# Attention score, exponential and weighting stages: interleaved head-pair layout, one PSUM slot for half-width groups, column-tiled score matmuls

A Trainium2 kernel in raw Bass, reviewed for correctness before it was run.

## The reference

~~~python
import numpy as np
import jax
import jax.numpy as jnp
def _softmax(x, axis=-1):
    return jax.nn.softmax(x, axis=axis)
def _gelu(x):
    return jax.nn.gelu(x, approximate=True)
def _silu(x):
    return jax.nn.silu(x)
def _sigmoid(x):
    return jax.nn.sigmoid(x)
def _layernorm(x, axis=-1, eps=1e-05):
    m = jnp.mean(x, axis=axis, keepdims=True)
    v = jnp.var(x, axis=axis, keepdims=True)
    return (x - m) / jnp.sqrt(v + eps)
def _scatter_add(tgt, idx, src, axis=0):
    return tgt.at[idx].add(src)
def _segment_sum(src, seg, n):
    return jax.ops.segment_sum(src, seg, n)
kernel_name = 'mk_macaron_d1_jaxref_r8_d968ab'
def setup_inputs(seed: int=0):
    np.random.seed(seed)
    _w = jnp.asarray
    def _L0_attn_setup():
        import jax, jax.numpy as jnp
        import numpy as np
        D_MODEL = 128
        N_HEADS = 4
        N_KV_HEADS = 2
        HEAD_DIM = D_MODEL // N_HEADS
        N_REP = N_HEADS // N_KV_HEADS
        EPS_RMS = 1e-06
        EPS_NORM = 1e-12
        def _rmsnorm(x, w):
            var = jnp.mean(jnp.square(x), axis=-1, keepdims=True)
            return x * jax.lax.rsqrt(var + EPS_RMS) * w
        def _l2norm(x):
            n = jnp.sqrt(jnp.sum(jnp.square(x), axis=-1, keepdims=True))
            return x / jnp.maximum(n, EPS_NORM)
        key = jax.random.key(seed)
        ks = jax.random.split(key, 8)
        B, L = (2, 512)
        s = 0.02
        return {'x': jax.random.normal(ks[0], (B, L, D_MODEL), dtype=jnp.float32), 'norm_w': jnp.ones((D_MODEL,), dtype=jnp.float32), 'Wq': jax.random.normal(ks[1], (D_MODEL, N_HEADS * HEAD_DIM), dtype=jnp.float32) * s, 'Wk': jax.random.normal(ks[2], (D_MODEL, N_KV_HEADS * HEAD_DIM), dtype=jnp.float32) * s, 'Wv': jax.random.normal(ks[3], (D_MODEL, N_KV_HEADS * HEAD_DIM), dtype=jnp.float32) * s, 'Wo': jax.random.normal(ks[4], (N_HEADS * HEAD_DIM, D_MODEL), dtype=jnp.float32) * s, 'gate': jnp.asarray(0.1, dtype=jnp.float32), 'log_temperature': jnp.asarray(np.log(10.0), dtype=jnp.float32)}
    _L0_attn_in = _L0_attn_setup()
    def _L0_ffn_setup():
        import jax, jax.numpy as jnp
        import numpy as np
        DIM = 128
        HIDDEN = 384
        SCALE = 1.0 / 127.0
        def _dequant(w_int, dtype):
            return w_int.astype(dtype) * jnp.asarray(SCALE, dtype)
        key = jax.random.key(seed)
        k_x, k_g, k_u, k_d = jax.random.split(key, 4)
        x = jax.random.normal(k_x, (4, 256, DIM), dtype=jnp.float32)
        w_gate = jax.random.randint(k_g, (HIDDEN, DIM), -127, 128, dtype=jnp.int32)
        w_up = jax.random.randint(k_u, (HIDDEN, DIM), -127, 128, dtype=jnp.int32)
        w_down = jax.random.randint(k_d, (DIM, HIDDEN), -127, 128, dtype=jnp.int32)
        return {'x': x, 'w_gate': w_gate, 'w_up': w_up, 'w_down': w_down}
    _L0_ffn_in = _L0_ffn_setup()
    _d = {'L0_attn_x': _L0_attn_in['x'], 'L0_attn_norm_w': _L0_attn_in['norm_w'], 'L0_attn_Wq': _L0_attn_in['Wq'], 'L0_attn_Wk': _L0_attn_in['Wk'], 'L0_attn_Wv': _L0_attn_in['Wv'], 'L0_attn_Wo': _L0_attn_in['Wo'], 'L0_attn_gate': _L0_attn_in['gate'], 'L0_attn_log_temperature': _L0_attn_in['log_temperature'], 'L0_ffn_w_gate': _L0_ffn_in['w_gate'], 'L0_ffn_w_up': _L0_ffn_in['w_up'], 'L0_ffn_w_down': _L0_ffn_in['w_down']}
    _x0 = _d['L0_attn_x']
    _d['L0_attn_x'] = jax.random.normal(jax.random.fold_in(jax.random.key(seed), 1), (8, 1024, 128), dtype=_x0.dtype)
    del _x0
    return _d
def reference(L0_attn_x, L0_attn_norm_w, L0_attn_Wq, L0_attn_Wk, L0_attn_Wv, L0_attn_Wo, L0_attn_gate, L0_attn_log_temperature, L0_ffn_w_gate, L0_ffn_w_up, L0_ffn_w_down):
    def _L0_attn_ref(x, norm_w, Wq, Wk, Wv, Wo, gate, log_temperature):
        import jax, jax.numpy as jnp
        import numpy as np
        D_MODEL = 128
        N_HEADS = 4
        N_KV_HEADS = 2
        HEAD_DIM = D_MODEL // N_HEADS
        N_REP = N_HEADS // N_KV_HEADS
        EPS_RMS = 1e-06
        EPS_NORM = 1e-12
        def _rmsnorm(x, w):
            var = jnp.mean(jnp.square(x), axis=-1, keepdims=True)
            return x * jax.lax.rsqrt(var + EPS_RMS) * w
        def _l2norm(x):
            n = jnp.sqrt(jnp.sum(jnp.square(x), axis=-1, keepdims=True))
            return x / jnp.maximum(n, EPS_NORM)
        B, L, D = x.shape
        h = _rmsnorm(x, norm_w)
        q = (h @ Wq).reshape(B, L, N_HEADS, HEAD_DIM).transpose(0, 2, 1, 3)
        k = (h @ Wk).reshape(B, L, N_KV_HEADS, HEAD_DIM).transpose(0, 2, 1, 3)
        v = (h @ Wv).reshape(B, L, N_KV_HEADS, HEAD_DIM).transpose(0, 2, 1, 3)
        if N_REP > 1:
            k = jnp.repeat(k, N_REP, axis=1)
            v = jnp.repeat(v, N_REP, axis=1)
        q = _l2norm(q)
        k = _l2norm(k)
        scale = jnp.exp(log_temperature)
        attn = jnp.einsum('bhqd,bhkd->bhqk', q, k) * scale
        causal = jnp.tril(jnp.ones((L, L), dtype=bool))
        attn = jnp.where(causal, attn, -jnp.inf)
        attn = jax.nn.softmax(attn, axis=-1)
        out = jnp.einsum('bhqk,bhkd->bhqd', attn, v).transpose(0, 2, 1, 3).reshape(B, L, D)
        out = out @ Wo
        return x + gate * out
    def _L0_ffn_ref(x, w_gate, w_up, w_down):
        import jax, jax.numpy as jnp
        import numpy as np
        DIM = 128
        HIDDEN = 384
        SCALE = 1.0 / 127.0
        def _dequant(w_int, dtype):
            return w_int.astype(dtype) * jnp.asarray(SCALE, dtype)
        wg = _dequant(w_gate, x.dtype)
        wu = _dequant(w_up, x.dtype)
        wd = _dequant(w_down, x.dtype)
        gate = jnp.einsum('bsd,hd->bsh', x, wg)
        up = jnp.einsum('bsd,hd->bsh', x, wu)
        h = jax.nn.silu(gate) * up
        return jnp.einsum('bsh,dh->bsd', h, wd)
    x = L0_attn_x
    x = x + 0.5 * _L0_ffn_ref(_layernorm(x, axis=-1), L0_ffn_w_gate, L0_ffn_w_up, L0_ffn_w_down)
    x = x + _L0_attn_ref(_layernorm(x, axis=-1), L0_attn_norm_w, L0_attn_Wq, L0_attn_Wk, L0_attn_Wv, L0_attn_Wo, L0_attn_gate, L0_attn_log_temperature)
    x = x + 0.5 * _L0_ffn_ref(_layernorm(x, axis=-1), L0_ffn_w_gate, L0_ffn_w_up, L0_ffn_w_down)
    return x
_drawn_inputs = setup_inputs
def setup_inputs(seed=0):
    import zlib
    import numpy as np
    out = dict(_drawn_inputs(seed))
    spreads = {'L0_attn_norm_w': (1.0, 0.6)}
    factors = {'L0_attn_Wq': 64.0, 'L0_attn_Wk': 64.0, 'L0_attn_Wv': 64.0, 'L0_attn_Wo': 64.0}
    for name, (base, spread) in spreads.items():
        noise = np.random.default_rng([zlib.crc32(name.encode()), seed]).standard_normal(out[name].shape)
        drawn = base * np.exp(spread * noise) if base else spread * noise
        out[name] = jnp.asarray(drawn.astype(out[name].dtype))
    for name, factor in factors.items():
        out[name] = (out[name] * factor).astype(out[name].dtype)
    return out
~~~

## The kernel before

This version passed the check below.

Parts that the change does not touch are left out, as marked.

~~~python
import concourse.bass as bass
from concourse import mybir
from contextlib import ExitStack
dt = mybir.dt
ALU = mybir.AluOpType
ACT = mybir.ActivationFunctionType
AXX = mybir.AxisListType.X
def macaron_kernel(nc, x, norm_w, wq, wk, wv, wo, gate, log_temp, w_gate, w_up, w_down, out):
    f32, f16, bf16, i32 = dt.float32, dt.float16, dt.bfloat16, dt.int32
    P = 128
    B, L, D = x.shape
    HID = w_gate.shape[0]
    NJ = HID // P
    DQ, DK = wq.shape[1], wk.shape[1]
    HD = 32
    NH, NKV = DQ // HD, DK // HD
    NQK = NH + NKV
    TPC = 4
    CH = TPC * P
    NT = B * L // P
    NC = NT // TPC
    TPB = L // P
    QCS = L // CH
    LN_EPS, RMS_EPS, L2_MIN = 1e-5, 1e-6, 1e-12
    QSCALE = 64.0
    HOT = 32.0
    MASKED = -3e38
# ... lines 28 to 30 left out
    with ctx:
        def sb(name, shape, d=f32):
            return ctx.enter_context(nc.sbuf_tensor(name, shape, d))
        def sem(name):
            return ctx.enter_context(nc.semaphore(name))
        X = sb("X", [P, NT, D])
# ... lines 37 to 48 left out
        WT = sb("WT", [P, 2, 3 * NJ, P], f16)
        qkvo = sb("qkvo", [P, DQ + 2 * DK + D])
        QKVO = sb("QKVO", [P, 2, DQ + 2 * DK + D], f16)
        NQKV = DQ + 2 * DK
# ... lines 53 to 70 left out
        MV = sb("MV", [P, NC, TPC, 2])
        RS, NB = [sb(n, [P, NC, TPC]) for n in ("RS", "NB")]
        NE = 10
        XN = [sb(f"XN{i}", [P, TPC, P]) for i in range(2)]
        XT = [sb(f"XT{i}", [P, 2, CH], f16) for i in range(2)]
        w_words = w_int.rearrange("p j n -> p (j n)")
        XS = [w_words[:, i * CH:(i + 1) * CH].bitcast(f16).rearrange("p (s t n) -> p s t n", s=2, t=TPC)
              for i in range(2)]
        NW = 1
        WD = sb("WD", [P, NW, P])
        SG = sb("SG", [P, NJ, CH])
        H = [sb(f"H{i}", [P, NJ, CH]) for i in range(2)]
        CUT = CH
        HH = [sb(f"HH{i}", [P, NJ * CH - CUT], f16) for i in range(2)]
        HL = [sb(f"HL{i}", [P, NJ * CH - CUT], f16) for i in range(2)]
        abns = sb("abns", [P, TPC, 6])
        AMV4 = sb("AMV", [P, 4, TPC, 2])
        AMV = [AMV4[:, i, :, :] for i in range(4)]
        AN = [sb(f"AN{i}", [P, TPC, P]) for i in range(2)]
        AS = [sb(f"AS{i}", [P, 2, TPC, P], f16) for i in range(2)]
        AXT = [sb(f"AXT{i}", [P, 2, CH], f16) for i in range(2)]
        RF4 = sb("RF", [P, 2, 4, TPC])
        FV, FT = [sb(n, [P, 2, 2, TPC]) for n in ("FV", "FT")]
        A4, B4 = [sb(n, [P, 4, TPC]) for n in ("A1", "B1")]
        rv, RMS = [[RF4[:, i, j, :] for j in range(4)] for i in range(2)]
        A1, B1 = [[v[:, j, :] for j in range(4)] for v in (A4, B4)]
        SQ = sb("SQ", [P, TPC, NQK * HD])
        SS2 = sb("SS", [P, 2, TPC, NQK])
        R2 = sb("R", [P, 2, TPC, NQK])
        RT = sb("RT", [P, 2, TPC, NQK])
        SS = [SS2[:, i, :, :] for i in range(2)]
        R = [R2[:, i, :, :] for i in range(2)]
        QN = [sb(f"QN{i}", [P, TPC, NQK, HD]) for i in range(2)]
        ST = [sb(f"ST{i}", [P, NQK, TPC, 4, HD], f16) for i in range(2)]
        QKT = [sb(f"QKT{i}", [P, QCS, NQK, CH], f16) for i in range(2)]
        V = [sb(f"V{i}", [P, TPB, NQKV]) for i in range(2)]
        PT = [sb(f"PT{i}", [P, NH, CH]) for i in range(2)]
        PVS = sb("PVS", [P, 2, CH])
        RD = sb("RD", [P, CH])
        MX = sb("MX", [P, 2, TPC, NH])
        MN = sb("MN", [P, TPC, NH])
        bridge = sb("bridge", [P, 1])
        ON = sb("ON", [P, CH])
        OH = sb("OH", [P, CH], f16)
        OL = sb("OL", [P, CH], f16)
        ps = ctx.enter_context(nc.psum_tensor("ps", [P, 8, CH], f32))
        bank = [ps[:, 2 * i:2 * i + 2, :] for i in range(4)]
        G, U = ps[:, 0:NJ, :], ps[:, NJ:2 * NJ, :]
        XP = bank[3][:, 0, :]
        DN = bank[3][:, 1, :].rearrange("p (t d) -> p t d", t=TPC)
        SCORES = bank[0:2]
        PVD = bank[2][:, :, :]
        MB = [bank[3][:, i, :] for i in range(2)]
        w_bank = [ps[:, 6, :], ps[:, 7, :], ps[:, 6, :], ps[:, 7, :], ps[:, 6, :]]
        w_parts = [(0, NJ), (NJ, 2 * NJ), (2 * NJ, 3 * NJ), (3 * NJ, 3 * NJ + 8), (3 * NJ + 8, 6 * NJ)]
        loads = [(0, 1), (1, 2)] + [(c, c + 2) for c in range(2, NC, 2)]
        s_xin = [sem(f"s_xin{i}") for i in range(len(loads))]
        s_w = [sem(f"s_w{i}") for i in range(3)]
# ... lines 129 to 136 left out
        (a_stat, a_rstd, a_coef, a_xn, a_y, a_xh, a_xl, a_sq, a_ss, a_inv, a_qn, a_hi, a_h2, a_lo, a_full,
         a_free, a_cp, a_s, a_exp, a_pv, a_pvc, a_rd, a_on, a_oh, a_ol, a_mx, a_last) = [sem("a_" + n) for n in (
            "stat", "rstd", "coef", "xn", "y", "xh", "xl", "sq", "ss", "inv", "qn", "hi", "h2", "lo",
            "full", "free", "cp", "s", "exp", "pv", "pvc", "rd", "on", "oh", "ol", "mx", "last")]
# ... lines 141 to 149 left out
        def drive(eng, step, n, head, tail):
# ... lines 151 to 155 left out
            for i in range(n - tail, n):
                step(i, i)
        def pipeline(eng, ops, early=(), after={}, loop=False, end=0):
            lo, hi = min(o for o, _ in ops), max(o for o, _ in ops)
            first, last = 8 - lo, NC - hi - 2 - end
            first += (last - first) % 2
            def step(k, c):
                for off, op in ops:
                    if 0 <= k + off < NC and (op, k + off) not in early:
                        op(k + off, c + off)
            def single(i):
                step(i, i)
                if i in after:
# ... lines 169 to 183 left out
        def tile(c, t):
            if isinstance(c, int):
                return X[:, c * TPC + t, :]
            return X[:, bass.ds(c * TPC + t, 1), :].rearrange("p t d -> p (t d)")
        def o_norm(e, m, first=False):
            e.wait_ge(a_pvc, 2 * m + 2)
            if not first:
# ... lines 191 to 194 left out
        def last_pv_out(e):
            e.wait_ge(a_pv, B * NG)
            e.wait_ge(a_on, 2 * B - 1)
            for i in range(2):
                e.tensor_copy(PVS[:, i, :], PVD[:, i, :]).then_inc(a_pvc, 1)
        def last_norm(e):
            m = 2 * B - 1
# ... lines 202 to 358 left out
        def ffn_act(e, ph, only=None, between={}):
# ... lines 360 to 368 left out
            def x_hi(k, c):
                g = c + NC * ph
                e.wait_ge(s_xn, g + 1)
                if k >= 2 or ph:
                    e.wait_ge(d_f[k % 2], (g - k % 2) * 8)
                if ph and k == 3:
                    e.wait_ge(s_xl, g)
                e.activation(XS[k % 2][:, 0, :, :], XN[k % 2][:, :, :], ACT.Copy).then_inc(s_xh, 1)
            def silu(k, c):
                g = c + NC * ph
                e.wait_ge(s_gate, g + 1)
                if k >= 1 or ph:
                    e.wait_ge(s_h, g)
                e.activation(SG[:, :, :], G, ACT.Silu, scale=k_silu[:, 0:1]).then_inc(s_silu, 1)
# ... lines 383 to 397 left out
                         (0, h_hi)],
                     early)
        def ffn_pe(e, ph, low, only=None, after={}, banks_read=None):
            def products(k, w, out, bank_free=lambda j: None):
                passes = [(0, 0), (0, 1)] + [(1, 0)] * low
                for j in range(NJ):
                    bank_free(j)
                    for a, (wp, xp) in enumerate(passes):
                        i = e.matmul(out[:, j, :], WT[:, wp, w * NJ + j, :], XT[k % 2][:, xp, :],
                                     start=a == 0, stop=a == len(passes) - 1)
                return i
            def gate_(k, c):
                g = c + NC * ph
                e.wait_ge(d_f[k % 2], (g - k % 2) * 8 + 16)
                if k >= 1 or ph:
                    e.wait_ge(s_silu, g)
                if ph == 0 and k == 0:
                    e.wait_ge(s_wt, 1)
                    if low:
                        e.wait_ge(s_wtl, 3)
                if ph and k == 0:
                    e.wait_ge(a_exp, 2 * NG * B)
                products(k, 0, G).then_inc(s_gate, 1)
            def up(k, c):
                g = c + NC * ph
                if k >= 1 or ph:
                    e.wait_ge(s_h, g)
                if ph == 0 and k == 0:
                    e.wait_ge(s_wt, 2)
                def sums_copied(j):
                    if ph and k == 0 and j:
                        e.wait_ge(a_pvc, 4 * B - 2 + j)
                products(k, 1, U, sums_copied).then_inc(s_up, 1)
                if ph and k == NC - 1:
                    down_of(k - 2, c - 2)
            def down(k, c):
                if not (ph and k == NC - 3):
                    down_of(k, c)
            def down_of(k, c):
                g = c + NC * ph
                e.wait_ge(s_h, g + 1)
                if ph and k == 0:
                    banks_read()
                if ph and k == NC - 2:
                    e.wait_ge(a_last, 2)
                elif ph and k == NC - 1:
                    e.wait_ge(s_res, g - 1)
                elif k >= 1 or ph:
                    e.wait_ge(s_res, g)
                dn = XP.rearrange("p (t d) -> p t d", t=TPC) if ph and k == NC - 2 else DN
                if ph == 0 and k == 0:
                    e.wait_ge(s_wtl, 1)
                    e.wait_ge(s_wd, 1)
                full = [(t, j) for j in range(NW) for t in range(TPC) if j * CH + t * P < CUT]
                split = [(t, j) for j in range(NJ) for t in range(TPC) if j * CH + t * P >= CUT]
                for n, (t, j) in enumerate(full):
                    e.matmul(dn[:, t, :], H[k % 2][:, j, t * P:(t + 1) * P], WD[:, j, :],
                             start=n == 0, stop=False, skip_group_check=True)
                for hp, wp in [(0, 0), (0, 1)][:1 + low] + [(1, 0)]:
                    if hp and ph and k == NC - 1:
                        e.wait_ge(s_hl_last, 1)
                    elif hp:
                        e.wait_ge(s_hl, g + 1)
                    elif not wp:
                        e.wait_ge(s_hh, g + 1)
                    for t, j in split:
                        o = j * CH + t * P - CUT
                        i = e.matmul(dn[:, t, :], (HH, HL)[hp][k % 2][:, o:o + P],
                                     WT[:, wp, 2 * NJ + j, :], start=False, stop=hp == 1,
                                     skip_group_check=True)
                i.then_inc(s_dn, 1)
# ... lines 469 to 481 left out
            pipeline(e, [(1, gate_), (-1, down), (0, last_wo), (1, up)], early, after, True, 0 if ph else 2)
        def project(e, dst, ts=range(TPC)):
            for t in ts:
                for a, (o_, wp) in enumerate([(OH, 0), (OL, 0), (OH, 1)]):
                    i_ = e.matmul(dst[:, t * P:(t + 1) * P], o_[:, t * P:(t + 1) * P],
                                  QKVO[:, wp, NQKV:], start=a == 0, stop=a == 2)
            return i_
        def row_groups(qc):
            d = TPC * qc
            return [[(i, 0, CH)] for i in range(d + 1)] + \
                [[(d + 1, 0, 3 * P), (d + 3, 3 * P, P)], [(d + 2, 0, 2 * P)]]
        groups = [(qc, tiles_) for qc in range(QCS) for tiles_ in row_groups(qc)]
        NG = len(groups)
        G0 = len(row_groups(0))
        USES = {0: [("qkv", 0, 0), ("qkv", 0, 1)], 1: [("qkv", 1, 0), ("qkv", 1, 1)],
                2: [("wo", 1)], 7: [("rows", 0)], 9: [("wo", 0), ("rows", 1)]}
        MOVED = {0: [], 1: [], 2: USES[0], 3: USES[1]}
        FIRST = [("qkv", h, c) for h in range(2) for c in range(2)] + [("rows", 0)]
        LATE = [("rows", 1)]
        def row_uses(half):
            return [("m", half, h, t, kb) for h in range(NH) for t in range(TPC)
                    for kb in range(half + 1)]
        def bank_uses(shift):
            def planned(us):
                return [v for u in us
                        for v in ([u] if u[0] != "rows" else row_uses(u[1]) if shift else [])]
            def uses_in(k, g):
                us = MOVED.get(g, USES.get(g, [])) if k == 0 else USES.get(g, [])
                return planned([u for u in us if not (u[0] != "wo" and k == B - 1)
                                and not (u == ("wo", 1) and k == 0)])
            seq = [(None, u) for u in planned(FIRST) + planned(LATE)] + \
                  [(k, u) for k in range(B) for g in range(NG) for u in uses_in(k, g)]
            reads = {a_cp: 0, a_free: 0}
            USE = {}
            for n, (k, u) in enumerate(seq):
                s = a_cp if u[0] == "qkv" else a_free
                reads[s] += 1
                USE[k, u] = (n, s, reads[s])
            in_batch = [u for g in range(NG) for u in uses_in(1, g)]
            PER = {a_cp: sum(u[0] == "qkv" for u in in_batch),
                   a_free: sum(u[0] != "qkv" for u in in_batch), a_full: len(in_batch)}
            def home(n):
                return XP if n < 4 else MB[n % 2]
            def at_batch(s, k, b, v):
                return v if k is None or isinstance(b, int) else v + (b - k) * PER[s]
            def await_full(e, k, b, u):
                n = USE[k, u][0]
                e.wait_ge(a_full, at_batch(a_full, k, b, n + 1))
                return home(n)
            def await_read(e, k, b, u):
                n, s, v = USE[k, u]
                e.wait_ge(s, at_batch(s, k, b, v))
            return uses_in, await_full, await_read, seq, USE, home
        def width(g):
            return sum(n for _, _, n in groups[g][1])
        def att_pe(e, shift, first=None, head=None):
            uses_in, _, await_read, seq, USE, home = bank_uses(shift)
            def scores(k, b, g, hp):
                qc, tiles_ = groups[g]
                G = b * NG + g
                if k * NG + g >= 1:
                    e.wait_ge(a_exp, 2 * G + hp - 1)
                if g == 0 and isinstance(b, int) and b == 0 and not shift:
                    if hp == 0:
                        e.wait_ge(d_k0, 16)
                        e.wait_ge(d_q0, 16)
                    else:
                        e.wait_ge(d_t[0], 16)
                elif hp == 0 and tiles_[0][0] == 0:
                    e.wait_ge((d_u if shift else d_t)[qc], b * 16 + 16)
                for i, o, n in tiles_:
                    for h in range(2):
                        i_ = e.matmul(SCORES[hp][:, h, o:o + n],
                                      QKT[k % 2][:, i // TPC, NH + hp, i % TPC * P:(i % TPC + 1) * P],
                                      QKT[k % 2][:, qc, 2 * hp + h, CH - n:CH], start=True, stop=True,
                                      skip_group_check=o > 0)
                    if i >= TPC * qc:
                        for h in range(2):
                            i_ = e.matmul(SCORES[hp][:, h, o:o + P], ident16[:, :], causal[:, :], start=False,
                                          stop=True, skip_group_check=True)
                i_.then_inc(a_s, 1)
            def weigh(k, b, g):
                qc, tiles_ = groups[g]
                G = b * NG + g
                e.wait_ge(a_exp, 2 * G + 2)
                again = tiles_[0][0] == 0 and k * QCS + qc >= 1
                if again:
                    e.wait_ge(a_pvc, 2 * (b * QCS + qc) - 1)
                for i, o, n in tiles_:
                    for h in range(NH):
                        v0 = DQ + DK + HD * (h // 2)
                        e.matmul(PVD[HD * h:HD * h + HD, 0, CH - n:CH], V[k % 2][:, i, v0:v0 + HD],
                                 PT[g % 2][:, h, o:o + n], start=i == 0, stop=i >= TPC * qc,
                                 skip_group_check=True)
                if again:
                    e.wait_ge(a_pvc, 2 * (b * QCS + qc))
                for i, o, n in tiles_:
                    for h in range(NH):
                        i_ = e.matmul(PVD[HD * h:HD * h + HD, 1, CH - n:CH], ones32[:, :],
                                      PT[g % 2][:, h, o:o + n], start=i == 0, stop=i >= TPC * qc,
                                      skip_group_check=True)
                i_.then_inc(a_pv, 1)
            def use(k, b, u):
                rb = 0 if k is None else b + 1 if u[0] != "wo" else b - u[1]
                n = USE[k, u][0]
                dst = home(n)
                if n == 0:
                    e.wait_ge(a_fac, 13)
                if 1 <= n < 4:
                    e.wait_ge(a_cp, n)
                if n >= 4:
                    pk, pu = seq[n - 2]
                    if k is None or isinstance(b, int):
                        await_read(e, pk, pk, pu)
                    else:
                        await_read(e, pk, b + (pk - k), pu)
                if u[0] == "qkv":
                    half = u[1]
                    e.wait_ge(d_x[half], rb * 16 + 16)
                    for t in range(2):
                        tt = 2 * u[2] + t
                        for a, (xp, wp) in enumerate([(0, 0), (1, 0), (0, 1)]):
                            i_ = e.matmul(dst[:, t * NQKV:(t + 1) * NQKV],
                                          AXT[half][:, xp, tt * P:(tt + 1) * P],
                                          QKVO[:, wp, 0:NQKV], start=a == 0, stop=a == 2)
                elif u[0] == "m":
                    half, h, t, kb = u[1:]
                    if (h, t, kb) == (0, 0, 0):
                        e.wait_ge(d_t[half], rb * 16 + 16)
                    kp = 0 if k is None else (k + 1) % 2
                    n_ = CH if kb < half else (t + 1) * P
                    i_ = e.matmul(dst[:, 0:n_], QKT[kp][:, half, h, t * P:(t + 1) * P],
                                  QKT[kp][:, kb, NH + h // 2, 0:n_], start=True, stop=True)
                    if kb == half:
                        i_ = e.matmul(dst[:, t * P:(t + 1) * P], causal[:, :], ident16[:, :],
                                      start=False, stop=True, skip_group_check=True)
                else:
                    e.wait_ge(a_ol, rb * 2 + u[1] + 1)
                    i_ = project(e, dst)
                i_.then_inc(a_full, 1)
            if first is not None:
                use(None, None, ("qkv",) + first)
# ... lines 624 to 632 left out
            def keep_running(n):
                for _ in range(n):
                    e.matmul(XP, ident16[:, :], WT[:, 0, 0:4, :].rearrange("p j n -> p (j n)"), start=True,
                             stop=True)
            if not shift:
                keep_running(8)
# ... lines 639 to 642 left out
            def step(k, b):
                for g in range(NG):
                    if g + 1 < NG:
                        scores(k, b, g + 1, 0)
                        scores(k, b, g + 1, 1)
                    elif k + 1 < B:
                        scores(k + 1, b + 1, 0, 0)
                        scores(k + 1, b + 1, 0, 1)
                    else:
                        head()
                    weigh(k, b, g)
                    if k == 0 and g == 0:
                        for u in late:
                            use(None, None, u)
                    if k == 0 and g == 2:
                        e.wait_ge(s_res, NC)
                    for u in uses_in(k, g):
                        use(k, b, u)
            drive(e, step, B, 1, 3)
        def projections_read(e, shift):
            await_read = bank_uses(shift)[2]
            for i in (1, 0):
                await_read(e, B - 1, B - 1, ("wo", i))
        def att_act(e, shift, first=None):
            _, await_full, await_read, _, _, _ = bank_uses(shift)
            def exps(k, b, g):
                n = width(g)
                G = b * NG + g
                for hp in range(2):
                    e.wait_ge(a_s, 2 * G + hp + 1)
                    if hp == 0 and k * NG + g >= 2:
                        e.wait_ge(a_pv, G - 1)
                    e.activation(PT[g % 2][:, 2 * hp:2 * hp + 2, 0:n], SCORES[hp][:, :, 0:n], ACT.Exp,
                                 scale=k_exp[:, 0:1]).then_inc(a_exp, 1)
            def x_hi(m, half):
                e.wait_ge(a_xn, m + 1)
                if m is not half:
                    e.wait_ge(d_x[half], (m - half) * 8)
                e.activation(AS[half][:, 0, :, :], AN[half][:, :, :], ACT.Copy).then_inc(a_xh, 1)
            def qkv_out(kk, m, k, b, half):
                for c in range(2):
                    v_out(kk, m, k, b, half, c)
                squares(kk, m, k, b, half)
            def v_out(kk, m, k, b, half, c):
                src = await_full(e, k, b, ("qkv", half, c))
                t0 = half * TPC + 2 * c
                e.activation(V[kk % 2][:, t0:t0 + 2, :], src.rearrange("p (t n) -> p t n", t=2),
                             ACT.Copy).then_inc(a_cp, 1)
            def squares(kk, m, k, b, half):
                await_read(e, k, b, ("qkv", half, 1))
                t0 = half * TPC
                if not (isinstance(m, int) and m < 1):
                    e.wait_ge(a_ss, 2 * m - 1)
                e.activation(SQ[:, :, :], V[kk % 2][:, t0:t0 + TPC, 0:DQ + DK], ACT.Square)\
                    .then_inc(a_sq, 1)
            def stack_hi(m, half):
                e.wait_ge(a_qn, m + 1)
                if not (isinstance(m, int) and m < 2):
                    e.wait_ge((d_u if shift else d_t)[half], (m - half) * 8)
                e.activation(ST[half][:, :, :, 0, :].rearrange("p h t d -> p t h d"),
                             QN[half][:, :, :, :], ACT.Copy).then_inc(a_hi, 1)
            def pv_out(m, G, first=False):
                e.wait_ge(a_pv, G)
                if not first:
                    e.wait_ge(a_on, m)
                for i in range(2):
                    e.activation(PVS[:, i, :], PVD[:, i, :], ACT.Copy).then_inc(a_pvc, 1)
            if first is not None:
                what, half, *c = first
                if what == "v_out":
                    v_out(0, half, None, None, half, *c)
                elif what == "squares":
                    squares(0, half, None, None, half)
                else:
                    stack_hi(half, half)
                return
            exps(0, 0, 0)
            HEAD = {4: 0, 5: 1, 7: 2}
            def step(k, b):
                m0 = 2 * (b + 1)
                for g in range(NG):
                    if g == 0 and k >= 1:
                        pv_out(b * 2 - 1, b * NG)
                    if g == G0 and k >= 1:
                        pv_out(b * 2, b * NG + G0)
                    if g + 1 < NG:
                        exps(k, b, g + 1)
                    elif k + 1 < B:
                        exps(k + 1, b + 1, 0)
                    if g == 1 and k >= 1:
                        o_hi(e, b * 2 - 1)
                    if g == 8:
                        o_hi(e, b * 2)
                    if k == B - 1 and g in HEAD:
                        ffn_act(e, 1, [("normalise", HEAD[g])])
                    if k == 0 and g == G0 - 1:
                        pv_out(0, G0, True)
                    if k + 1 < B:
                        if k == 0 and g in (0, 1):
                            x_hi(2 + g, g)
                        g_ = g - 2 if k == 0 else g
                        if g_ == 0:
                            qkv_out(k + 1, m0, k, b, 0)
                        elif g_ == 1:
                            for c in range(2):
                                v_out(k + 1, m0 + 1, k, b, 1, c)
                        if g == (4 if k == 0 else G0):
                            squares(k + 1, m0 + 1, k, b, 1)
                        g_ = g - 1 if k == 0 else g
                        if g_ in (4, 5):
                            stack_hi(m0 + (g_ == 5), int(g_ == 5))
                    if k + 2 < B and g == NG - 2:
                        x_hi(m0 + 2, 0)
                        x_hi(m0 + 3, 1)
            drive(e, step, B, 1, 3)
            e.activation(warm[:, :], lt_t[:, :], ACT.Silu)
        def att_pool(e, first=None):
            def rstds(m, q):
                rstds_a(m, q)
                rstds_b(m, q)
            def rstds_a(m, q):
                e.wait_ge(a_stat, 2 * m + 2)
                if not (isinstance(m, int) and m < 4):
                    e.wait_ge(a_y, m - 3)
                e.tensor_tensor(rv[q], AMV[q][:, :, 1], eps_ln[:, 0, :], ALU.add).then_inc(a_coef, 1)
                e.wait_ge(a_coef, 5 * m - 9)
                e.tensor_tensor(RMS[q], rv[q], eps_rms[:, :], ALU.mult).then_inc(a_coef, 1)
                e.wait_ge(a_coef, 5 * m - 8)
                e.tensor_tensor(RMS[q], RMS[q], AMV[q][:, :, 1], ALU.add)
                e.tensor_tensor(rv[q], rv[q], nhalf[:, 0, :], ALU.pow).then_inc(a_coef, 1)
            def rstds_b(m, q):
                e.wait_ge(a_coef, 5 * m - 7)
# ... lines 775 to 780 left out
            def x_lo(m, half):
                if isinstance(m, int) and m < 2:
                    e.wait_ge(a_xh0, m + 1)
                else:
                    e.wait_ge(a_xh, m - 1)
                e.tensor_tensor(AS[half][:, 1, :, :], AN[half][:, :, :], AS[half][:, 0, :, :],
                                ALU.subtract).then_inc(a_xl, 1)
            def stack_lo(m, half):
                e.wait_ge(a_hi, m + 1)
                qn = QN[half].rearrange("p t h d -> p h t d")
                e.tensor_tensor(ST[half][:, 0:NH, :, 2, :], qn[:, 0:NH, :, :],
                                ST[half][:, 0:NH, :, 0, :], ALU.subtract)
                e.tensor_tensor(ST[half][:, NH:NQK, :, 1, :], qn[:, NH:NQK, :, :],
                                ST[half][:, NH:NQK, :, 0, :], ALU.subtract).then_inc(a_lo, 1)
            if first is not None:
                {"rstds_a": rstds_a, "rstds_b": rstds_b, "x_hi": first_x_hi, "x_lo": x_lo,
# ... lines 797 to 825 left out
        def att_dve(e, shift, first=None):
# ... lines 827 to 863 left out
            def sums(m, half):
# ... lines 865 to 868 left out
                e.tensor_scalar(SS[half][:, :, :], SS[half][:, :, :], 1.0 / (QSCALE * QSCALE), k_lim[:, 0:1],
                                ALU.mult, ALU.max).then_inc(a_ss, 1)
            def root(done, n, S2, Y, T, rounds=(0, 3), seed=True):
                if rounds[0] == 0 and seed:
                    e.tensor_scalar(Y.bitcast(i32), S2.bitcast(i32), -0.5, float(0x5f3759df), ALU.mult,
# ... lines 874 to 916 left out
            def stack_hi2(m, half):
# ... lines 918 to 920 left out
                e.tensor_copy(ST[half][:, 0:NH, :, 1, :], ST[half][:, 0:NH, :, 0, :])
                e.tensor_copy(ST[half][:, NH:NQK, :, 2, :], ST[half][:, NH:NQK, :, 0, :]).then_inc(a_h2, 1)
            def rows(m, k, b, half):
                if not shift:
                    return
                for _, h, t, kb in [u[1:] for u in row_uses(half)]:
                    src = await_full(e, k, b, ("m", half, h, t, kb))
                    e.tensor_reduce(MX[:, kb, t, h:h + 1], src[:, 0:CH if kb < half else (t + 1) * P],
                                    AXX, ALU.max).then_inc(a_free, 1)
                await_read(e, k, b, ("m", half, NH - 1, TPC - 1, half))
                e.tensor_tensor(MN[:, :, :], MX[:, 0, :, :], MX[:, half, :, :], ALU.max)\
                    .then_inc(a_mx, 1)
# ... lines 933 to 976 left out
            def step(k, b):
# ... lines 978 to 1015 left out
                if later:
                    add_norm(m0 + 2, m0 + 2, q)
                    add_norm(m0 + 3, m0 + 3, q + 1)
                if nxt:
                    rows(m0 + 1, k, b, 1)
            drive(e, step, B, 1, 3)
            last_pv_out(e)
# ... lines 1023 to 1026 left out
        def by_heat(e, att, hot, rest=lambda: None):
            with e.If(hot < 1):
                att(e, False)
                rest()
            with e.Else():
                att(e, True)
                rest()
        def turn_ffn(e, ph, c):
            g = c + NC * ph
            e.wait_ge(s_xl, g + 1)
            if g >= 2:
                e.wait_ge(s_up, g - 1)
            e.dma_start(XT[c % 2].rearrange("p s (t n) -> p (s t) n", n=P),
                        XS[c % 2].rearrange("p s t n -> p (s t) n"), transpose=True)\
                .then_inc(d_f[c % 2], 16)
        def turn_x(e, m):
            e.wait_ge(a_xl, m + 1)
            if m >= 2:
                e.wait_ge(a_cp, 2 * m - 2)
            e.dma_start(AXT[m % 2].rearrange("p s (t n) -> p (s t) n", n=P),
                        AS[m % 2].rearrange("p s t n -> p (s t) n"), transpose=True)\
                .then_inc(d_x[m % 2], 16)
        def turn(e, shift):
            def stack(m, lo, hi, done):
                e.dma_start(QKT[m // QCS % 2][:, m % 2, lo:hi, :].rearrange("p h (t n) -> p (h t) n", n=P),
                            ST[m % 2][:, lo:hi, :, :, :].rearrange("p h t s d -> p (h t) (s d)"),
                            transpose=True).then_inc(done, 16)
            def qk(m):
                e.wait_ge(a_lo, m + 1)
                e.wait_ge(a_h2, m + 1)
                if m // QCS >= 2:
                    e.wait_ge(a_exp, (m // QCS - 1) * 2 * NG)
                if m == 0 and not shift:
                    stack(0, NH, NQK, d_k0)
                    stack(0, 0, 2, d_q0)
                    stack(0, 2, NH, d_t[0])
                    return
                stack(m, 0, NQK, d_t[m % 2])
                if shift:
                    e.wait_ge(a_mx, 3 * m + 3)
                    stack(m, 0, NH, d_u[m % 2])
            for k in range(B):
                for half in range(2):
                    qk(2 * k + half)
                for half in range(2):
                    if k + 1 < B:
                        turn_x(e, 2 * k + 2 + half)
        on_all = [[0, P], [1, 1]]
        @block.sync
        def _(e):
            e.dma_start(X[:, 0:TPC, :], xt[:, 0:TPC, :]).then_inc(s_xin[0], 16)
            e.dma_start(w_int[:, 0:NJ, :], w_gate.rearrange("(j p) d -> p j d", p=P)).then_inc(s_w[0], 16)
            e.dma_start(w_int[:, NJ:2 * NJ, :], w_up.rearrange("(j p) d -> p j d", p=P))\
# ... lines 1080 to 1143 left out
        def _(e):
# ... lines 1145 to 1156 left out
            e.wait_ge(s_lt, 16)
            e.activation(k_exp[:, :], lt_t[:, :], ACT.Exp).then_inc(s_kact, 1)
            e.activation(warm[:, :], lt_t[:, :], ACT.Silu)
            def weights_out(r):
# ... lines 1161 to 1186 left out
        def _(e):
# ... lines 1188 to 1261 left out
            def weights_factors():
# ... lines 1263 to 1268 left out
                e.wait_ge(s_wready, 2)
            def rows(*stage):
                return lambda: att_dve(e, False, stage)
            def stage(name):
# ... lines 1273 to 1299 left out
        def _(e):
# ... lines 1301 to 1304 left out
            e.matmul(bank[0][0:1, 1, 0:P], colmax[:, 4:5], ident32[:, :], is_transpose=True,
                     start=True, stop=True).then_inc(s_wpe, 1)
            e.wait_ge(s_wprep, 2)
            e.matmul(bank[1][:, 0, 0:4], m4[:, 3:4].to_broadcast([4, P]), ident32[0:4, 0:4],
                     start=True, stop=True).then_inc(s_wpe, 1)
            e.wait_ge(s_low, 1)
            low = e.value_load(loflag[0:1, 0:1], min_val=0, max_val=1)
            blocks = [(s, j) for s in range(2) for j in range(3 * NJ)]
            def turn_weights(parts):
                for r in parts:
                    e.wait_ge(s_wprep, 3 + min(r, 3))
                    if r == 4:
                        e.wait_ge(s_wtl, 1)
# ... lines 1318 to 1351 left out
_INS = ["L0_attn_x", "L0_attn_norm_w", "L0_attn_Wq", "L0_attn_Wk", "L0_attn_Wv", "L0_attn_Wo",
        "L0_attn_gate", "L0_attn_log_temperature", "L0_ffn_w_gate", "L0_ffn_w_up", "L0_ffn_w_down"]
def kernel(**inputs):
# ... lines 1355 to 1359 left out
    for name in _INS:
# ... lines 1361 to 1364 left out
        args.append(nc.dram_tensor(f"in_{name}", a.shape, mybir.dt.from_np(a.dtype),
                                   kind="ExternalInput").ap())
    shape = arrays["in_L0_attn_x"].shape
    args.append(nc.dram_tensor("result", shape, mybir.dt.float32, kind="ExternalOutput").ap())
# ... lines 1369 to 1372 left out
~~~

## The change

Score tiles move to a layout in which each block of 128 queries holds its two heads side by side, so one matmul serves both heads of a pair, and each score matmul is split into four 32-key column tiles. The two half-width groups per batch then need only one two-bank score slot instead of two, so ScalarE issues 18 full-width exponentials per batch instead of 20. Semaphore targets are recounted in slots (`SLOT0`, `NS`), `weigh` reads the new layout through strided views, and the second `stack_hi` moves one group later in steady state.

~~~diff
--- before.py
+++ after.py
@@ -103,9 +103,9 @@
         QN = [sb(f"QN{i}", [P, TPC, NQK, HD]) for i in range(2)]
         ST = [sb(f"ST{i}", [P, NQK, TPC, 4, HD], f16) for i in range(2)]
         QKT = [sb(f"QKT{i}", [P, QCS, NQK, CH], f16) for i in range(2)]
         V = [sb(f"V{i}", [P, TPB, NQKV]) for i in range(2)]
-        PT = [sb(f"PT{i}", [P, NH, CH]) for i in range(2)]
+        PT = [sb(f"PT{i}", [P, 2, 2 * CH]) for i in range(2)]
         PVS = sb("PVS", [P, 2, CH])
         RD = sb("RD", [P, CH])
         MX = sb("MX", [P, 2, TPC, NH])
         MN = sb("MN", [P, TPC, NH])
@@ -415,9 +415,9 @@
                     e.wait_ge(s_wt, 1)
                     if low:
                         e.wait_ge(s_wtl, 3)
                 if ph and k == 0:
-                    e.wait_ge(a_exp, 2 * NG * B)
+                    e.wait_ge(a_exp, NS * B)
                 products(k, 0, G).then_inc(s_gate, 1)
             def up(k, c):
                 g = c + NC * ph
                 if k >= 1 or ph:
@@ -531,17 +531,31 @@
             def await_read(e, k, b, u):
                 n, s, v = USE[k, u]
                 e.wait_ge(s, at_batch(s, k, b, v))
             return uses_in, await_full, await_read, seq, USE, home
-        def width(g):
-            return sum(n for _, _, n in groups[g][1])
+        def slots(g):
+            return 2 if sum(n for _, _, n in groups[g][1]) == CH else 1
+        SLOT0 = [sum(slots(j) for j in range(g)) for g in range(NG)]
+        NS = sum(slots(g) for g in range(NG))
+        def score_bank(g, hp, col):
+            if slots(g) == 1:
+                return SCORES[SLOT0[g] % 2][:, hp, :]
+            return SCORES[(SLOT0[g] + hp) % 2][:, col // CH, :]
+        def pieces(o, n):
+            at = 2 * o
+            while at < 2 * (o + n):
+                end = min((at // CH + 1) * CH, 2 * (o + n))
+                yield at, end - at
+                at = end
+        COLUMN_TILES = [slice(c, c + HD) for c in range(0, P, HD)]
         def att_pe(e, shift, first=None, head=None):
             uses_in, _, await_read, seq, USE, home = bank_uses(shift)
             def scores(k, b, g, hp):
                 qc, tiles_ = groups[g]
-                G = b * NG + g
-                if k * NG + g >= 1:
-                    e.wait_ge(a_exp, 2 * G + hp - 1)
+                single = slots(g) == 1
+                n_slot = SLOT0[g] + (0 if single else hp)
+                if k * NS + n_slot >= 2 and not (single and hp):
+                    e.wait_ge(a_exp, b * NS + n_slot - 1)
                 if g == 0 and isinstance(b, int) and b == 0 and not shift:
                     if hp == 0:
                         e.wait_ge(d_k0, 16)
                         e.wait_ge(d_q0, 16)
@@ -549,37 +563,50 @@
                         e.wait_ge(d_t[0], 16)
                 elif hp == 0 and tiles_[0][0] == 0:
                     e.wait_ge((d_u if shift else d_t)[qc], b * 16 + 16)
                 for i, o, n in tiles_:
-                    for h in range(2):
-                        i_ = e.matmul(SCORES[hp][:, h, o:o + n],
-                                      QKT[k % 2][:, i // TPC, NH + hp, i % TPC * P:(i % TPC + 1) * P],
-                                      QKT[k % 2][:, qc, 2 * hp + h, CH - n:CH], start=True, stop=True,
-                                      skip_group_check=o > 0)
-                    if i >= TPC * qc:
-                        for h in range(2):
-                            i_ = e.matmul(SCORES[hp][:, h, o:o + P], ident16[:, :], causal[:, :], start=False,
+                    masked = i >= TPC * qc
+                    rows = COLUMN_TILES
+                    key0 = i % TPC * P
+                    for at, w in pieces(o, n):
+                        q0 = CH - n + at // 2 - o
+                        q = QKT[k % 2][:, qc, 2 * hp:2 * hp + 2, q0:q0 + w // 2]
+                        dst = score_bank(g, hp, at)[:, at % CH:at % CH + w]
+                        for r in rows:
+                            i_ = e.matmul(dst[r, :].rearrange("p (s a n) -> p s a n", a=2, n=P),
+                                          QKT[k % 2][:, i // TPC, NH + hp, key0 + r.start:key0 + r.stop],
+                                          q.rearrange("p a (s n) -> p s a n", n=P), start=True, stop=True,
+                                          skip_group_check=o > 0)
+                    if masked:
+                        dst = score_bank(g, hp, 2 * o)[:, 2 * o % CH:2 * o % CH + 2 * P]
+                        for r in rows:
+                            i_ = e.matmul(dst[r, :].rearrange("p (a n) -> p a n", n=P), ident16[:, r],
+                                          causal[:, :].unsqueeze(1).to_broadcast([P, 2, P]), start=False,
                                           stop=True, skip_group_check=True)
-                i_.then_inc(a_s, 1)
+                if hp or not single:
+                    i_.then_inc(a_s, 1)
+            def weights_of(g, h, o, n):
+                return PT[g % 2][:, h // 2, 2 * o:2 * (o + n)].rearrange("p (s a n) -> p s a n", a=2, n=P)[:, :, h % 2, :]
+            def sums_of(h, i, n):
+                return PVD[HD * h:HD * h + HD, i, CH - n:CH].rearrange("p (s n) -> p s n", n=P)
             def weigh(k, b, g):
                 qc, tiles_ = groups[g]
-                G = b * NG + g
-                e.wait_ge(a_exp, 2 * G + 2)
+                e.wait_ge(a_exp, b * NS + SLOT0[g] + slots(g))
                 again = tiles_[0][0] == 0 and k * QCS + qc >= 1
                 if again:
                     e.wait_ge(a_pvc, 2 * (b * QCS + qc) - 1)
                 for i, o, n in tiles_:
                     for h in range(NH):
                         v0 = DQ + DK + HD * (h // 2)
-                        e.matmul(PVD[HD * h:HD * h + HD, 0, CH - n:CH], V[k % 2][:, i, v0:v0 + HD],
-                                 PT[g % 2][:, h, o:o + n], start=i == 0, stop=i >= TPC * qc,
+                        e.matmul(sums_of(h, 0, n), V[k % 2][:, i, v0:v0 + HD],
+                                 weights_of(g, h, o, n), start=i == 0, stop=i >= TPC * qc,
                                  skip_group_check=True)
                 if again:
                     e.wait_ge(a_pvc, 2 * (b * QCS + qc))
                 for i, o, n in tiles_:
                     for h in range(NH):
-                        i_ = e.matmul(PVD[HD * h:HD * h + HD, 1, CH - n:CH], ones32[:, :],
-                                      PT[g % 2][:, h, o:o + n], start=i == 0, stop=i >= TPC * qc,
+                        i_ = e.matmul(sums_of(h, 1, n), ones32[:, :],
+                                      weights_of(g, h, o, n), start=i == 0, stop=i >= TPC * qc,
                                       skip_group_check=True)
                 i_.then_inc(a_pv, 1)
             def use(k, b, u):
                 rb = 0 if k is None else b + 1 if u[0] != "wo" else b - u[1]
@@ -665,15 +692,15 @@
                 await_read(e, B - 1, B - 1, ("wo", i))
         def att_act(e, shift, first=None):
             _, await_full, await_read, _, _, _ = bank_uses(shift)
             def exps(k, b, g):
-                n = width(g)
                 G = b * NG + g
-                for hp in range(2):
-                    e.wait_ge(a_s, 2 * G + hp + 1)
-                    if hp == 0 and k * NG + g >= 2:
+                for i in range(slots(g)):
+                    e.wait_ge(a_s, b * NS + SLOT0[g] + i + 1)
+                    if i == 0 and k * NG + g >= 2:
                         e.wait_ge(a_pv, G - 1)
-                    e.activation(PT[g % 2][:, 2 * hp:2 * hp + 2, 0:n], SCORES[hp][:, :, 0:n], ACT.Exp,
+                    dst = PT[g % 2][:, i, :].rearrange("p (c n) -> p c n", c=2) if slots(g) == 2 else PT[g % 2][:, :, 0:CH]
+                    e.activation(dst, SCORES[(SLOT0[g] + i) % 2][:, :, :], ACT.Exp,
                                  scale=k_exp[:, 0:1]).then_inc(a_exp, 1)
             def x_hi(m, half):
                 e.wait_ge(a_xn, m + 1)
                 if m is not half:
@@ -747,11 +774,11 @@
                             for c in range(2):
                                 v_out(k + 1, m0 + 1, k, b, 1, c)
                         if g == (4 if k == 0 else G0):
                             squares(k + 1, m0 + 1, k, b, 1)
-                        g_ = g - 1 if k == 0 else g
-                        if g_ in (4, 5):
-                            stack_hi(m0 + (g_ == 5), int(g_ == 5))
+                        g_ = 4 if k else 5
+                        if g in (g_, 6):
+                            stack_hi(m0 + (g == 6), int(g == 6))
                     if k + 2 < B and g == NG - 2:
                         x_hi(m0 + 2, 0)
                         x_hi(m0 + 3, 1)
             drive(e, step, B, 1, 3)
@@ -1054,9 +1081,9 @@
             def qk(m):
                 e.wait_ge(a_lo, m + 1)
                 e.wait_ge(a_h2, m + 1)
                 if m // QCS >= 2:
-                    e.wait_ge(a_exp, (m // QCS - 1) * 2 * NG)
+                    e.wait_ge(a_exp, (m // QCS - 1) * NS)
                 if m == 0 and not shift:
                     stack(0, NH, NQK, d_k0)
                     stack(0, 0, 2, d_q0)
                     stack(0, 2, NH, d_t[0])
~~~

## The check

The check is the build for the chip, then a run in the instruction-level simulator with its race detector on. The run must end, and the outputs must be finite and agree with the reference within bounds. The ways it can end:

A. it passes
B. a data race: two accesses to the same memory (SBUF, PSUM or DRAM) that nothing orders, a PSUM bank conflict among them
C. a semaphore race: a wait that different increments can meet, or an increment or clear that is not ordered with a wait and can change what the wait sees
D. deadlock or hang: instructions wait on each other for ever, whether the build finds the cycle, the simulator stops, or the run times out
E. NaN or inf turns up in an output or on the way
F. wrong values: finite, but they differ from the reference by more than the check allows
G. a read of memory that was never written or still holds another tile's data, or an access out of bounds
H. the build refuses the kernel: no space, an operand or instruction that the hardware rules do not allow, or a check of the builder such as low-precision accumulation
I. the chip stops the program with an error

## The review, before the run

**Slot arithmetic.** With L=1024 and CH=512, `groups` has NG=10 entries. Their widths give slots 2,2,1,2,2,2,2,2,2,1, so `SLOT0` = 0,2,4,5,7,9,11,13,15,17 and `NS` = 18. `NS` is even, so the bank `(SLOT0[g] + hp) % 2` is the same in every batch, including the dynamic loop. `score_bank` and `exps` pick the same bank pair.

**a_s.** `if hp or not single: i_.then_inc(a_s, 1)` gives 18 increments per batch. `exps` waits `b * NS + SLOT0[g] + i + 1`, which matches. For a single slot the increment comes after hp 1, so both halves are written.

**a_exp.** ACT issues 18 per batch. `scores` waits `b * NS + n_slot - 1`, so slot n-2, the last user of that bank pair, has been read. Slot 0 of the next batch waits 18(b+1)-1. That covers slot 16, which is the bank 0 pair. Slot 1 waits for slot 17. A single group waits only at hp 0, which frees both of its banks. `weigh` waits `SLOT0[g] + slots(g)`. `gate_` waits 144 of 144. `qk` was rescaled to `(m // QCS - 1) * NS`. No shown wait keeps the old count.

**Deadlock.** PE runs scores(g+1), then weigh(g). The tightest place follows a single group: scores(3,1) is slot 6 and waits a_exp ≥ 5, so exps(2). That needs a_s ≥ 5 and a_pv ≥ 1, both produced in PE steps 0 and 1. The other groups follow the old pattern.

**stack_hi move.** For k ≥ 1, half 1 goes from g=5 to g=6, which puts only `exps(k, 7)` before it. That exponential needs scores(7) and weigh(5). PE has no uses at g=5 or 6 that wait for DVE, so no new cycle forms. Its users still wait on a_hi, a_lo, a_h2 and d_t.

**PT reuse.** `exps` still waits `a_pv, G - 1` before writing `PT[g % 2]`, and NG is even. The size is unchanged: 2·1024 against 4·512.

**Indices.** `pieces(0, 384)` yields (0,512) and (512,256). Its q0 values are 128 and 384, covering queries 128–383 and 384–511. `pieces(384, 128)` yields (768,256) with q0=384. Every piece stays in one bank and is at most 512 columns. Both sides of each matmul are `[.., s, 2, 128]`. `weights_of` picks block s and head `h % 2`, and `sums_of` maps s to `CH - n + 128 s`, the same query. All 1024 columns of every slot are written, so `exps` reads no stale or unwritten PSUM.

**Mask.** The first 256 interleaved columns of a diagonal tile are its diagonal query block for both heads. `ident16[:, r]` transposed times `causal` gives rows r of the mask, broadcast over the heads.

**PSUM bits.** The Trainium skill's PSUM page says that a starting matmul clears bits over the bank in the quadrants it writes. Each column tile is one quadrant, so the four starts do not disturb each other. In group 1, tile 3's start clears the bits of bank 1 columns 0–255, but nothing accumulates there afterwards. Its own mask lands on freshly set bits. `PVD` already relied on per-quadrant starts in the version that passed.

**Group check.** Every unskipped score matmul starts and stops in one instruction, so no group stays open. The masks and the o>0 tiles skip the check.

**Operand rules.** 32-column stationaries at PSUM partitions 0/32/64/96 are already used by `weigh`. A zero-step moving operand is a plain access pattern, and each operand has at most three free dimensions.

**Numerics.** Products, dtypes and accumulation order over key tiles are unchanged.

**Least trust.** The least certain place is the mask matmul with `causal[:, :].unsqueeze(1).to_broadcast([P, 2, P])` under `start=False` on column tiles. It depends on builder acceptance and on per-quadrant bits, and the `PVD` precedent supports the second. A smaller residue is a use of `PT` or `a_exp` in omitted lines.

Chances: A 88%, B 2%, C 1%, D 3%, E 1%, F 2%, G 0.5%, H 2%, I 0.5%.

Forecast: A.

## The result

The version passed the check. It also gave the right result on a Trainium2 chip.

## Which parts matter

Each of these was run through the same check:

- the change without its part at lines 573 to 574 (from `e.matmul(PVD[HD * h:HD * h + HD, 0, CH - n:CH], V[k % 2][:, i, v0:v0 +`) of the kernel before: was refused by the build ("IndexError: index 2 for dimension 1 is out of range [0, 2) for [128, 2, 1024]. Note bass does not support negative indexing. /   line 688, in att_pe: drive(e, step, B, 1, 3) /   line 152, in drive: step(i, i)")

## Why

**Slot counts.** With L = 1024 and CH = 512 there are ten groups. Those at g = 2 and g = 9 are 256 wide and take one slot. The rest take two, so `SLOT0` is 0,2,4,5,7,9,11,13,15,17 and `NS` is 18.

PE signals with `if hp or not single: i_.then_inc(a_s, 1)`, which gives 18 increments per batch. ACT issues 18 exponentials, and `a_s` is awaited at `b * NS + SLOT0[g] + i + 1`. An increment on both passes of a half-width group would let its exponential start before the second head pair was written (not run).

**Score bank reuse.** Slot n may overwrite its bank pair once slot n-2 has been read. `e.wait_ge(a_exp, b * NS + n_slot - 1)` says exactly that.
- The hard edge follows a single group. At g = 3, hp 0 uses slot 5 in pair 1 and waits for 4, and hp 1 uses slot 6 in pair 0 and waits for 5, the half-width exponential.
- Across batches, slot 0 waits for 18b - 1, which covers slot 16. Slot 1 waits for 18b, which covers slot 17.
- The bank is chosen as `(SLOT0[g] + hp) % 2`, without the batch number. That is right only because 18 is even. An odd `NS` would make the bank of slot n-2 differ at the batch edge.

**Recounted waits.** `e.wait_ge(a_exp, NS * B)` asks for 144, and 144 arrive. The old `2 * NG * B` would ask for 160 and never be met (not run). `qk` now waits for `(m // QCS - 1) * NS`, the end of the batch that last used that `QKT` buffer.

**Layout.** `pieces` cuts at bank edges. Tile 1 of the g = 1 group gives (0, 512) and (512, 256), and its partner gives (768, 256). Their query starts are 128, 384 and 384. Writer and reader agree: scores store `(s a n)`, and `weights_of` selects `h % 2` in the same pattern, with `h // 2` as the pair. `sums_of` maps block s to the same queries.

The one run with a part left out supports this. With the old first `weigh` matmul kept, `PT[g % 2]` is indexed by h = 2 in a tile of shape [128, 2, 1024], and the build refuses with an IndexError. That shows the reader must change together with the tile. It does not test whether the new view picks the right columns; the passing run does.

**PT reuse.** `e.wait_ge(a_pv, G - 1)` still means that the weighing two groups earlier has finished, and `PT` has two copies.

**Mask and written bits.** The Trainium skill's "PSUM — Partial Sum Buffer" says a starting matmul clears written bits over its bank in the quadrants it writes. Each column tile is exactly one quadrant, so the four starts do not disturb one another. In the g = 1 group, tile 3's start clears bits in the second bank, but tile 1's mask goes to the first bank and is already issued. Tile 3's own mask lands on fresh bits. A start at other columns of the same bank and quadrant, between a column tile's scores and its mask, would make the mask overwrite the scores (not run).

**stack_hi.** Only half 1 for k ≥ 1 moves, from g = 5 to g = 6. One more `exps` call, that of group 7, now precedes it. That needs `scores` issued in PE's step g = 6. In the shifted form PE first waits for half 1's transpose in the `("rows", 1)` uses of step g = 9, later in PE order.

**Not settled.** The DVE order around `stack_hi2` is left out above. No run separates the column tiling, the slot scheme and the `stack_hi` move from each other.

## On a chip

The version also gave the right result on a Trainium2 chip, so column-tiled starts and the accumulating mask worked there as simulated. The result line states only the right result, and the rest is inferred from it; that concurrent column tiles may write one bank in disjoint partitions rests on the Trainium skill's "PSUM — Partial Sum Buffer". The one chip result shown does not settle other inputs or timings.

## The review in hindsight

The forecast of A was right. What decided it was listing `SLOT0` with real numbers, counting 18 increments of `a_s` and `a_exp` per batch against each shown wait, noting that `NS` is even, and carrying the check over the batch edge. Working `pieces(0, 384)` through to its query starts settled the writer's query ranges, and reading `weights_of` and `sums_of` against them settled the reader's.

The place given least trust, the broadcast mask with `start=False`, was a fair choice: the build accepted it and the values agreed.

One step was thinner than it reads. For `stack_hi` the review says PE "has no uses at g=5 or 6 that wait for DVE, so no new cycle forms". It did not follow the consumers of half 1 to the `("rows", 1)` uses at g = 9, where `e.wait_ge(d_t[half], rb * 16 + 16)` stands. Following them confirms the conclusion on the PE side.

## What to carry to other kernels

When pieces of work stop taking equal numbers of buffer slots, list each piece's slot start, recount every semaphore total per trip, and check the reuse wait across the trip edge. If a buffer is picked by slot parity without the trip number, check that the slots per trip are even. When a layout is interleaved, derive the writer's and the reader's index for one split tile: the run with the old reader was refused because an index left the tile's range, which does not test the choice of columns.
